# A change to a kernel

A Trainium2 kernel in Tile. Each change is traced through the code before it is run; then its result is given, and at the end why.

## The inputs

The reference program's inputs, by name, type and shape:

~~~text
x: float32 [4, 64, 64, 96]
L0_conv_in_proj_w: float32 [384, 96]
L0_conv_conv_w: float32 [192, 1, 3, 3]
L0_conv_conv_b: float32 [192]
L0_conv_x_proj_weight: float32 [4, 38, 192]
L0_conv_dt_projs_weight: float32 [4, 192, 6]
L0_conv_dt_projs_bias: float32 [4, 192]
L0_conv_A_logs: float32 [768, 16]
L0_conv_Ds: float32 [768]
L0_conv_ln_gamma: float32 [192]
L0_conv_ln_beta: float32 [192]
L0_conv_out_proj_w: float32 [96, 192]
L1_conv_in_proj_w: float32 [384, 96]
L1_conv_conv_w: float32 [192, 1, 3, 3]
L1_conv_conv_b: float32 [192]
L1_conv_x_proj_weight: float32 [4, 38, 192]
L1_conv_dt_projs_weight: float32 [4, 192, 6]
L1_conv_dt_projs_bias: float32 [4, 192]
L1_conv_A_logs: float32 [768, 16]
L1_conv_Ds: float32 [768]
L1_conv_out_norm_g: float32 [192]
L1_conv_out_norm_b: float32 [192]
L1_conv_out_proj_w: float32 [96, 192]
L2_attn_Wqkv: float32 [96, 288]
L2_attn_bqkv: float32 [288]
L2_attn_Wff: float32 [96, 96]
L2_attn_bff: float32 [96]
L2_ffn_W1: float32 [384, 96]
L2_ffn_b1: float32 [384]
L2_ffn_W2: float32 [96, 384]
L2_ffn_b2: float32 [96]
L3_attn_Wqkv: float32 [96, 288]
L3_attn_bqkv: float32 [288]
L3_attn_Wff: float32 [96, 96]
L3_attn_bff: float32 [96]
L3_ffn_W1: float32 [384, 96]
L3_ffn_b1: float32 [384]
L3_ffn_W2: float32 [96, 384]
L3_ffn_b2: float32 [96]
~~~

## The kernel

This version passes the check below. Lines that stand in the diff are not repeated here, as marked.

~~~python
from contextlib import ExitStack
import numpy as np
import concourse.bass as bass
import concourse.tile as tile
from concourse import mybir
from concourse._compat import with_exitstack
F32 = mybir.dt.float32
F16 = mybir.dt.float16
# ... lines 9 to 18 stand in the diff
E = 192
# ... lines 20 to 32 stand in the diff
LN_EXP = "natural_log_exp_and_others"
SQRT_HALF = 0.7071067811865476
def scan_view(t, k, c):
    part, half = t.ap[0], t.ap[1]
    if k == 0:
        off, steps = TC * c, (HW, 1)
    elif k == 1:
        off, steps = ROWS * c, (1, HW)
    elif k == 2:
        off, steps = L - 1 - TC * c, (-HW, -1)
# ... lines 43 to 48 stand in the diff
    return t.rearrange("p h (r w) -> p h r w", w=HW)
class Consts:
    def __init__(self, nc, pool, a):
        def load(name, shape):
# ... lines 53 to 316 stand in the diff
    wp = ctx.enter_context(tc.tile_pool(name="tw", bufs=1))
    raw_p = ctx.enter_context(tc.tile_pool(name="traw", bufs=2))
    big = ctx.enter_context(tc.tile_pool(name="tbig", bufs=2))
    cp = ctx.enter_context(tc.tile_pool(name="tchunk", bufs=3))
    p_a = ctx.enter_context(tc.tile_pool(name="tp_a", bufs=3, space=PSUM))
    p_h = ctx.enter_context(tc.tile_pool(name="tp_h", bufs=3, space=PSUM))
    p_kv = ctx.enter_context(tc.tile_pool(name="tp_kv", bufs=2, space=PSUM))
    def quantised(name, shape, back=False):
        raw = raw_p.tile(shape, F32, name="raw" + ("b" if back else ""))
        nc.sync.dma_start(raw, a[name])
        q = wp.tile(shape, FP8, name=name + "q")
        nc.vector.tensor_copy(q, raw, saturate=False)
        if not back:
            return q
        f = wp.tile(shape, F32, name=name + "f")
        nc.vector.tensor_copy(f, q)
        return f
    def load(name, shape, at=0):
        t = wp.tile([at + shape[0]] + shape[1:], F32, name=name)
        nc.sync.dma_start(t[at : at + shape[0]], a[name])
        return t
    ws = {}
    for pre in layers:
        ws[pre] = {
            "kv": load(pre + "attn_kv", [C + 1, 2 * C]),
            "q_t": load(pre + "attn_q_t", [C, C + 1]),
            "ff": load(pre + "attn_Wff", [C, C]),
            "bff": load(pre + "attn_bff", [1, C], at=C),
            "w1": quantised(pre + "ffn_W1", [C, HID]),
            "b1": quantised(pre + "ffn_b1", [128, NF], back=True),
            "w2": quantised(pre + "ffn_W2", [128, NF, C]),
            "b2": quantised(pre + "ffn_b2", [C, 1], back=True),
        }
    def layernorm(t, cut, out, **quant):
        mu = p_a.tile([128, TC], F32, name="pa")
        nc.tensor.matmul(mu[:C], cst.mean_c, t[:, cut], start=True, stop=True)
        tcn = cp.tile([C, TC], F32, name="tcn")
        nc.vector.tensor_tensor(tcn, mu[:C], t[:, cut], ALU.subtract)
        sq = cp.tile([C, TC], F32, name="sq")
        nc.scalar.activation(sq, tcn, AF.Square)
        var = p_a.tile([128, TC], F32, name="pa")
        nc.tensor.matmul(var[:C], cst.mean_c, sq, start=True, stop=True)
        ln = cp.tile([C, TC], F32, name="ln")
        r = cp.tile([C, TC], F32, name="r")
        neg_rsqrt(nc, cst, var[:C], ln, r, sq)
        nc.vector.tensor_tensor(out, tcn, r, ALU.mult, **quant)
    def attention(t, w):
        tn = big.tile([C + 1, L], F32, name="tn")
        nc.gpsimd.memset(tn[C : C + 1, :], 1.0)
        vk_ps = p_kv.tile([C, C], F32, name="vk_ps")
        for c in range(NC):
            layernorm(t, slice(c * TC, (c + 1) * TC), tn[:C, c * TC : (c + 1) * TC])
            for g in range(TC // 256):
                kv_ps = p_h.tile([128, TC], F32, name="ph")
                kv_ps = kv_ps[:, : 4 * C].rearrange("p (s m) -> p s m", s=2)
                first = c * TC + g * 256
                for s in range(2):
                    nc.tensor.matmul(
                        kv_ps[:, s],
                        tn[:, first + s * 128 : first + (s + 1) * 128],
                        w["kv"],
                        start=True,
                        stop=True,
                    )
                kv = cp.tile([128, 2, 2 * C], F32, name="kv")
                nc.scalar.copy(kv, kv_ps)
                for s in range(2):
                    nc.tensor.matmul(
                        vk_ps,
                        kv[:, s, C:],
                        kv[:, s, :C],
                        start=first + s == 0,
                        stop=first + 256 == L and s == 1,
                    )
        vk = cp.tile([C, C], F32, name="vk")
        nc.vector.tensor_tensor(vk, vk_ps, cst.mask, ALU.mult)
        m_ps = p_kv.tile([C, C], F32, name="vk_ps")
        nc.tensor.matmul(m_ps, vk, w["ff"], start=True, stop=True)
        m1 = cp.tile([C, C], F32, name="m1")
        nc.vector.tensor_copy(m1, m_ps)
        m_ps = p_kv.tile([C + 1, C], F32, name="vk_ps")
        nc.tensor.matmul(m_ps, w["q_t"], m1, start=True, stop=True)
        m2 = cp.tile([C + 1, C], F32, name="m2")
        nc.vector.tensor_copy(m2, m_ps)
        nc.vector.tensor_tensor(m2[C : C + 1], m2[C : C + 1], w["bff"][C : C + 1], ALU.add)
        for c in range(NC):
            cut = slice(c * TC, (c + 1) * TC)
            o = p_a.tile([128, TC], F32, name="pa")
            nc.tensor.matmul(o[:C], m2, tn[:, cut], start=True, stop=True)
            nc.vector.tensor_tensor(t[:, cut], t[:, cut], o[:C], ALU.add)
    def ffn(t, w):
        for c in range(NC):
            cut = slice(c * TC, (c + 1) * TC)
            xq = cp.tile([C, TC], FP8, name="xq")
            layernorm(t, cut, xq, saturate=False)
            h16 = cp.tile([128, NF, TC], F16, name="h16")
            for f in range(NF):
                h_ps = p_h.tile([128, TC], F32, name="ph")
                nc.tensor.matmul(
                    h_ps, w["w1"][:, f * 128 : (f + 1) * 128], xq, start=True, stop=True
                )
                nc.scalar.copy(h16[:, f], h_ps)
                nc.vector.tensor_scalar(
                    h16[:, f], h16[:, f], w["b1"][:, f : f + 1], 0.0, ALU.add, ALU.max
                )
            hq = cp.tile([128, NF, TC], FP8, name="hq")
            nc.vector.tensor_copy(hq, h16, saturate=False)
            o = p_a.tile([128, TC], F32, name="pa")
            for f in range(NF):
                nc.tensor.matmul(o[:C], w["w2"][:, f], hq[:, f], start=f == 0, stop=f == NF - 1)
            o16 = cp.tile([C, TC], F16, name="o16")
            nc.scalar.copy(o16, o[:C])
            nc.vector.tensor_scalar_add(o16, o16, w["b2"])
            nc.vector.tensor_tensor(t[:, cut], t[:, cut], o16, ALU.add)
# ... lines 431 to 437 stand in the diff
        nc.sync.dma_start(x_out[b], t)
def body(tc, a, out):
    nc = tc.nc
# ... lines 441 to 480 stand in the diff
        a[p + "kv"] = wb[:, C:]
        a[p + "q_t"] = wb[:, :C].T
        a[p + "Wff"] = i[p + "Wff"]
        a[p + "bff"] = i[p + "bff"][None]
        p = n + "ffn_"
        a[p + "W1"] = i[p + "W1"].T
        a[p + "b1"] = i[p + "b1"].reshape(NF, 128).T
        a[p + "W2"] = i[p + "W2"].T.reshape(NF, 128, C).transpose(1, 0, 2)
        a[p + "b2"] = i[p + "b2"][:, None]
    return {k: np.ascontiguousarray(v) for k, v in a.items()}
def kernel(**inputs):
    import concourse.bacc as bacc
    from concourse.bass_utils import run_bass_kernel_spmd as run
    inputs = {k: np.asarray(v) for k, v in inputs.items()}
    arrays = {f"in_{k}": v for k, v in {**laid_out(inputs), **constants()}.items()}
    nc = bacc.Bacc("TRN2", target_bir_lowering=False, num_devices=1)
    a = {
        k[3:]: nc.dram_tensor(k, v.shape, mybir.dt.from_np(v.dtype), kind="ExternalInput").ap()
        for k, v in arrays.items()
    }
    out = nc.dram_tensor("out", (B, C, L), F32, kind="ExternalOutput").ap()
    with tile.TileContext(nc) as tc:
# ... lines 503 to 506 stand in the diff
~~~

## The check

Each version is built for the chip and then run in the instruction-level simulator with its race detector on. The run must end, and the outputs must be finite and agree with the reference within bounds. A version can fail by a data race, a semaphore race, a deadlock, NaN or inf, wrong values, a read of memory that it has not written, or a refusal by the build. The simulator fills memory that was never written with NaN and refuses most reads of bytes that still belong to an earlier tile. Tile gives a tile its slot at its first write; tiles of one tag take their slots in the order in which the code first writes them, while other ready work may be reordered; a deadlock over slots is found when the kernel is built.

## Change 1, to the kernel above

~~~diff
--- before.py
+++ after.py
@@ -9,10 +9,10 @@
 FP8 = mybir.dt.float8e5
 AF = mybir.ActivationFunctionType
 ALU = mybir.AluOpType
-AX = mybir.AxisListType
 PSUM = bass.MemoryType.PSUM
 DRAM = bass.MemoryType.DRAM
 B = 4
+NP = B // 2
 HW = 64
 L = HW * HW
 C = 96
@@ -20,13 +20,14 @@
 NS = 16
 R = 6
 K = 4
+G = 2 * K
 PAD = HW + 2
 TC = 512
 NC = L // TC
 ROWS = TC // HW
-EG = 8
-NJ = C // EG
-JG = 4
+EB = 24
+NEB = E // EB
+XD = 2 * NS + R + 1
 HID = 384
 NF = HID // 128
 EPS = 1e-5
@@ -43,6 +44,8 @@
     else:
         off, steps = L - 1 - ROWS * c, (-1, -HW)
     return bass.AP(t.tensor, t.offset + off, [part, half, [steps[0], ROWS], [steps[1], HW]])
+def view(t, off, *dims):
+    return bass.AP(t.tensor, t.offset + off, [t.ap[0]] + [list(d) for d in dims])
 def rows(t):
     if len(t.shape) == 2:
         return t.rearrange("p (r w) -> p r w", w=HW)
@@ -53,264 +56,470 @@
             t = pool.tile(shape, F32, name=name)
             nc.sync.dma_start(t, a[name])
             return t
-        self.rep = load("rep", [C, NJ, 128])
-        self.sel = load("sel", [128, C + NJ - 1])
+        self.rep = load("rep", [128, 128])
+        self.perm = load("perm", [128, K, 128])
+        self.gmask = load("gmask", [128, G])
         self.group = load("group", [C, C])
         self.mask = load("mask", [C, C])
-        self.mean_e = pool.tile([C, C], F32, name="mean_e")
-        nc.vector.memset(self.mean_e, 1.0 / E)
+        self.one_row = load("one_row", [XD, 1])
         self.mean_c = pool.tile([C, C], F32, name="mean_c")
         nc.vector.memset(self.mean_c, 1.0 / C)
         self.eps = pool.tile([128, 1], F32, name="eps")
         nc.vector.memset(self.eps, EPS)
-        self.one = pool.tile([128, 1], F32, name="one")
-        nc.vector.memset(self.one, 1.0)
 def neg_rsqrt(nc, cst, var, ln, r, sq):
-    nc.scalar.activation(ln, var, AF.Ln, bias=cst.eps[:C])
+    nc.scalar.activation(ln, var, AF.Ln, bias=cst.eps[: var.shape[0]])
     nc.scalar.activation(r, ln, AF.Exp, scale=-0.5)
     nc.scalar.activation(sq, r, AF.Square, scale=SQRT_HALF)
     nc.vector.scalar_tensor_tensor(sq, var, EPS, sq, ALU.add, ALU.mult)
     nc.vector.scalar_tensor_tensor(r, sq, 1.5, r, ALU.subtract, ALU.mult)
-@with_exitstack
-def ssm_layer(ctx: ExitStack, tc, cst, a, pre, x_in, x_out):
-    nc = tc.nc
-    wp = ctx.enter_context(tc.tile_pool(name=pre + "w", bufs=1))
-    big = ctx.enter_context(tc.tile_pool(name=pre + "big", bufs=1))
-    cp = ctx.enter_context(tc.tile_pool(name=pre + "chunk", bufs=1))
-    sp = ctx.enter_context(tc.tile_pool(name=pre + "scan", bufs=4))
-    small = ctx.enter_context(tc.tile_pool(name=pre + "small", bufs=2))
-    dp = ctx.enter_context(tc.tile_pool(name=pre + "dram", bufs=3, space=DRAM))
-    p_da = ctx.enter_context(tc.tile_pool(name=pre + "p_da", bufs=3, space=PSUM))
-    p_y = ctx.enter_context(tc.tile_pool(name=pre + "p_y", bufs=2, space=PSUM))
-    p_two = ctx.enter_context(tc.tile_pool(name=pre + "p_two", bufs=1, space=PSUM))
-    p_one = ctx.enter_context(tc.tile_pool(name=pre + "p_one", bufs=1, space=PSUM))
-    in_w = wp.tile([C, 2 * E], F32, name="in_w")
-    nc.sync.dma_start(in_w, a[pre + "in_proj_w"])
-    taps = wp.tile([C, 9, E], F32, name="taps")
-    nc.sync.dma_start(taps, a[pre + "conv_w"].unsqueeze(0).broadcast_to([C, 9, E]))
-    conv_b = wp.tile([C, 2], F32, name="conv_b")
-    nc.sync.dma_start(conv_b, a[pre + "conv_b"])
-    dt_b = wp.tile([C, K, 2], F32, name="dt_b")
-    nc.sync.dma_start(dt_b, a[pre + "dt_projs_bias"])
-    ds_k = wp.tile([C, 2, K], F32, name="ds_k")
-    nc.sync.dma_start(ds_k, a[pre + "Ds"])
-    gam = wp.tile([C, 2], F32, name="gam")
-    nc.sync.dma_start(gam, a[pre + "gamma"])
-    bet = wp.tile([C, 2], F32, name="bet")
-    nc.sync.dma_start(bet, a[pre + "beta"])
-    out_w = wp.tile([C, 2, C], F32, name="out_w")
-    nc.sync.dma_start(out_w, a[pre + "out_proj_w"])
-    a_col = wp.tile([128, K, 2, NJ], F32, name="a_col")
-    nc.sync.dma_start(a_col, a[pre + "A_logs"])
-    xp_t = wp.tile([C, K, 2, R + 2 * NS], F32, name="xp_t")
-    nc.sync.dma_start(xp_t, a[pre + "x_proj_t"])
-    xp_dt = wp.tile([R, K, E], F32, name="xp_dt")
-    nc.sync.dma_start(xp_dt, a[pre + "x_proj_dt"])
-    dt_w = wp.tile([R, K, E], F32, name="dt_w")
-    nc.sync.dma_start(dt_w, a[pre + "dt_projs_weight"])
-    nc.vector.tensor_tensor(
-        taps, taps, in_w[:, :E].unsqueeze(1).broadcast_to([C, 9, E]), ALU.mult
-    )
-    nc.scalar.activation(a_col, a_col, AF.Exp)
-    nc.vector.tensor_scalar_mul(a_col, a_col, -1.0)
-    ds = wp.tile([C, 2], F32, name="ds")
-    nc.vector.tensor_reduce(ds, ds_k, AX.X, ALU.add)
-    bc_w = wp.tile([C, K, 2, 2, 128], F32, name="bc_w")
-    dl_w = wp.tile([C, K, 2, E], F32, name="dl_w")
-    for k in range(K):
+class Phase:
+    def __init__(self, pre, pair, x_in, x_out):
+        self.pre, self.pair, self.x_in, self.x_out = pre, pair, x_in, x_out
+class Scans:
+    def __init__(self, tc, ctx, cst, a):
+        nc = self.nc = tc.nc
+        self.tc, self.cst, self.a = tc, cst, a
+        def pool(name, bufs, **space):
+            return ctx.enter_context(tc.tile_pool(name=name, bufs=bufs, **space))
+        self.dram = pool("stage", 2, space=DRAM)
+        self.keep = pool("keep", 2)
+        self.units = pool("units", 2)
+        self.p_a = pool("p_a", 2, space=PSUM)
+        self.p_y = pool("p_y", 2, space=PSUM)
+        self.p_bg = pool("p_bg", 2, space=PSUM)
+    def bank(self):
+        return self.p_bg.tile([128, TC], F32, name="bg")
+    def prepare(self, ph):
+        nc, cst, a, pre = self.nc, self.cst, self.a, ph.pre
+        ph.gs = self.keep.tile([C, 2, 2], F32, name="gs", bufs=3)
+        ph.delta = [self.dram.tile([G, E, TC], F32, name="delta", bufs=2 * NC) for _ in range(NC)]
+        ph.du = [self.dram.tile([G, E, TC], F32, name="du", bufs=2 * NC) for _ in range(NC)]
+        ph.bc = [self.dram.tile([G, 2 * NS, TC], F32, name="bc", bufs=2 * NC) for _ in range(NC)]
+        ph.ud = self.dram.tile([C, 2, HW, 2, 64], F32, name="ud")
+        ph.y = self.dram.tile([G, 64, NEB, 8, 8, EB], F32, name="y")
+        x = ph.x_in[ph.pair]
+        with self.tc.tile_pool(name="prep", bufs=1) as wp:
+            def load(name, shape, at=0):
+                t = wp.tile([at + shape[0]] + shape[1:], F32, name=name)
+                nc.sync.dma_start(t[at:], a[pre + name])
+                return t
+            xp = load("x_proj", [C, K, 2, XD])
+            dt_w = load("dt_w", [R + 1, K, E], at=2 * NS)
+            conv_b = load("conv_b", [C, 2])
+            ds = load("Ds", [C, 2, K])
+            dsum = wp.tile([C, 2], F32, name="dsum")
+            nc.vector.tensor_reduce(dsum, ds, mybir.AxisListType.X, ALU.add)
+            yield
+            st = wp.tile([C, 2, 8, 6], F32, name="st")
+            with self.tc.tile_pool(name="stats", bufs=2) as rp:
+                for hl in range(8):
+                    raw = rp.tile([C, 8, 2, 64], F32, name="raw")
+                    nc.sync.dma_start(raw, x[:, hl * 8 : hl * 8 + 8])
+                    for i in range(2):
+                        nc.vector.bn_stats(st[:, i, hl], raw[:, :, i])
+                    yield
+            for i in range(2):
+                mv = wp.tile([C, 2], F32, name="mv")
+                nc.vector.bn_aggr(mv, st[:, i].rearrange("p c s -> p (c s)"))
+                ps = self.bank()
+                nc.tensor.matmul(ps[:C, :1], cst.group, mv[:, 0:1], start=True, stop=True)
+                gs = ph.gs[:, i]
+                nc.vector.tensor_copy(gs[:, 0:1], ps[:C, :1])
+                d = wp.tile([C, 1], F32, name="d")
+                nc.vector.tensor_tensor(d, mv[:, 0:1], gs[:, 0:1], ALU.subtract)
+                nc.vector.scalar_tensor_tensor(d, d, d, mv[:, 1:2], ALU.mult, ALU.add)
+                ps = self.bank()
+                nc.tensor.matmul(ps[:C, :1], cst.group, d, start=True, stop=True)
+                ln = wp.tile([C, 2], F32, name="ln")
+                neg_rsqrt(nc, cst, ps[:C, :1], ln[:, 0:1], gs[:, 1:2], ln[:, 1:2])
+                nc.vector.tensor_scalar_mul(gs[:, 1:2], gs[:, 1:2], -1.0)
+                yield
+            for i in range(2):
+                xc = wp.tile([C, 2, L], F32, name="xc")
+                yield from self.convolve(ph, i, x, xc, conv_b, dsum)
+                with self.tc.tile_pool(name="steps", bufs=2) as sp:
+                    for c in range(NC):
+                        for k in range(K):
+                            yield from self.steps(ph, sp, xc, xp, dt_w, i, k, c)
+    def convolve(self, ph, i, x, xc, conv_b, dsum):
+        nc, a, pre = self.nc, self.a, ph.pre
+        with self.tc.tile_pool(name="conv", bufs=1) as cp:
+            in_w = cp.tile([C, E], F32, name="in_w")
+            nc.sync.dma_start(in_w, a[pre + "in_proj_w"][:, :E])
+            taps = cp.tile([C, 9, E], F32, name="taps")
+            nc.sync.dma_start(taps, a[pre + "conv_w"].unsqueeze(0).broadcast_to([C, 9, E]))
+            nc.vector.tensor_tensor(
+                taps, taps, in_w.unsqueeze(1).broadcast_to([C, 9, E]), ALU.mult
+            )
+            xn = cp.tile([C, PAD, PAD], F32, name="xn")
+            for edge in (xn[:, 0, :], xn[:, PAD - 1, :], xn[:, 1 : PAD - 1, 0], xn[:, 1 : PAD - 1, PAD - 1]):
+                nc.vector.memset(edge, 0.0)
+            for hl in range(8):
+                raw = cp.tile([C, 8, 8, 8], F32, name="rawi", bufs=2)
+                nc.sync.dma_start(
+                    raw.rearrange("c a h w -> c a (h w)"), x[:, hl * 8 : hl * 8 + 8, i]
+                )
+                yield
+                nc.vector.tensor_scalar(
+                    view(xn, (1 + hl) * PAD + 1, (1, 8), (8 * PAD, 8), (8, 8)),
+                    raw,
+                    ph.gs[:, i, 0:1],
+                    ph.gs[:, i, 1:2],
+                    ALU.subtract,
+                    ALU.mult,
+                )
+            for c in range(NC):
+                for h in range(2):
+                    yield
+                    ps = self.bank()
+                    for tap in range(9):
+                        dy, dx = divmod(tap, 3)
+                        nc.tensor.matmul(
+                            rows(ps[:C]),
+                            taps[:, tap, h * C : (h + 1) * C],
+                            xn[:, ROWS * c + dy : ROWS * (c + 1) + dy, dx : dx + HW],
+                            start=tap == 0,
+                            stop=tap == 8,
+                        )
+                    nc.scalar.activation(
+                        xc[:, h, c * TC : (c + 1) * TC], ps[:C], AF.Silu, bias=conv_b[:, h : h + 1]
+                    )
+            for h in range(2):
+                yield
+                xu = cp.tile([C, PAD, PAD], F32, name="xn")
+                for hl in range(8):
+                    nc.scalar.activation(
+                        view(xu, hl * 512, (64, 8), (8, 8), (1, 8)),
+                        view(xc, h * L + hl * HW, (1, 8), (8 * HW, 8), (8, 8)),
+                        AF.Copy,
+                        scale=dsum[:, h : h + 1],
+                    )
+                nc.sync.dma_start(ph.ud[:, h, :, i], view(xu, 0, (64, HW), (1, 64)))
+    def steps(self, ph, sp, xc, xp, dt_w, i, k, c):
+        nc, cst = self.nc, self.cst
+        g = 2 * k + i
+        u = scan_view(xc, k, c)
+        ps = self.bank()
         for h in range(2):
-            nc.vector.tensor_copy(
-                bc_w[:, k, h].rearrange("p m (n e) -> p (m n) e", e=EG),
-                xp_t[:, k, h, R:].unsqueeze(2).broadcast_to([C, 2 * NS, EG]),
-            )
-            ps = p_one.tile([128, TC], F32, name="ps1")
+            nc.tensor.matmul(rows(ps[:XD]), xp[:, k, h], u[:, h], start=h == 0, stop=h == 1)
+        xd = sp.tile([XD, TC], F32, name="xd")
+        nc.scalar.activation(xd, ps[:XD], AF.Identity, bias=cst.one_row)
+        yield
+        nc.sync.dma_start(ph.bc[c][g], xd[: 2 * NS])
+        delta = sp.tile([C, 2, TC], F32, name="dl")
+        raw = []
+        for m in range(2):
+            ps = self.bank()
             nc.tensor.matmul(
-                ps[:C, :E], xp_dt[:, k, h * C : (h + 1) * C], dt_w[:, k, :], start=True, stop=True
-            )
-            nc.scalar.copy(dl_w[:, k, h], ps[:C, :E])
-    stats_of = {}
-    def conv(b):
-        xn = big.tile([C, PAD, PAD], F32, name="xn")
-        nc.gpsimd.memset(xn[:, 0, :], 0.0)
-        nc.gpsimd.memset(xn[:, PAD - 1, :], 0.0)
-        nc.gpsimd.memset(xn[:, 1 : PAD - 1, 0], 0.0)
-        nc.gpsimd.memset(xn[:, 1 : PAD - 1, PAD - 1], 0.0)
-        st = small.tile([C, NC, 6], F32, name="st")
-        for c in range(NC):
-            mid = xn[:, 1 + ROWS * c : 1 + ROWS * (c + 1), 1 : 1 + HW]
-            nc.sync.dma_start(mid, rows(x_in[b, :, c * TC : (c + 1) * TC]))
-            nc.vector.bn_stats(st[:, c, :], mid)
-        mv = small.tile([C, 2], F32, name="mv")
-        nc.vector.bn_aggr(mv, st.rearrange("p c s -> p (c s)"))
-        ps = p_one.tile([128, TC], F32, name="ps1")
-        nc.tensor.matmul(ps[:C, :1], cst.group, mv[:, 0:1], start=True, stop=True)
-        gs = small.tile([C, 2], F32, name="gs", bufs=3)
-        nc.vector.tensor_copy(gs[:, 0:1], ps[:C, :1])
-        d = small.tile([C, 1], F32, name="d")
-        nc.vector.tensor_tensor(d, mv[:, 0:1], gs[:, 0:1], ALU.subtract)
-        nc.vector.scalar_tensor_tensor(d, d, d, mv[:, 1:2], ALU.mult, ALU.add)
-        ps = p_one.tile([128, TC], F32, name="ps1")
-        nc.tensor.matmul(ps[:C, :1], cst.group, d, start=True, stop=True)
-        ln = small.tile([C, 2], F32, name="ln")
-        neg_rsqrt(nc, cst, ps[:C, :1], ln[:, 0:1], gs[:, 1:2], ln[:, 1:2])
-        nc.vector.tensor_scalar_mul(gs[:, 1:2], gs[:, 1:2], -1.0)
-        stats_of[b] = gs
-        for c in range(NC):
-            mid = xn[:, 1 + ROWS * c : 1 + ROWS * (c + 1), 1 : 1 + HW]
-            nc.vector.tensor_scalar(mid, mid, gs[:, 0:1], gs[:, 1:2], ALU.subtract, ALU.mult)
-        xc = big.tile([C, 2, L], F32, name="xc")
-        for c in range(NC):
+                ps[:C], dt_w[2 * NS :, k, m * C : (m + 1) * C], xd[2 * NS :], start=True, stop=True
+            )
+            raw.append(ps)
+        yield
+        for m in range(2):
+            nc.scalar.activation(delta[:, m], raw[m][:C], AF.Softplus)
+        yield
+        du = sp.tile([C, 2, TC], F32, name="du_sb")
+        nc.vector.tensor_tensor(rows(du), rows(delta), u, ALU.mult)
+        nc.sync.dma_start(ph.delta[c][g].rearrange("(h q) t -> q h t", h=2), delta)
+        yield
+        nc.sync.dma_start(ph.du[c][g].rearrange("(h q) t -> q h t", h=2), du)
+    def start_phase(self, ph):
+        nc = self.nc
+        ph.a_col = self.keep.tile([128, E], F32, name="a_col")
+        nc.sync.dma_start(ph.a_col, self.a[ph.pre + "A_logs"])
+        nc.scalar.activation(ph.a_col, ph.a_col, AF.Exp)
+        nc.vector.tensor_scalar_mul(ph.a_col, ph.a_col, -1.0)
+        ph.carry = self.keep.tile([128, E], F32, name="carry")
+    def start_chunk(self, ph, c):
+        nc = self.nc
+        if c == 0:
+            self.start_phase(ph)
+        ph.b = self.units.tile([128, TC], F32, name="b")
+        nc.sync.dma_start(ph.b, ph.bc[c][:, :NS])
+        ph.c_next = self.units.tile([128, TC], F32, name="c", bufs=1)
+        nc.sync.dma_start(ph.c_next, ph.bc[c][:, NS:])
+    def weights(self, ph):
+        ph.cw = []
+        for l1 in range(4):
+            cw = self.units.tile([128, 32, 4 * G], F32, name="cw", bufs=4)
+            for t in range(4):
+                b, m = divmod(t, 2)
+                self.nc.gpsimd.tensor_tensor(
+                    view(cw, t, (256, 4), (32, 8), (4, G)),
+                    view(ph.c_next, 256 * b + 64 * l1 + 8 * m, (16, 4), (1, 8), (0, G)),
+                    view(self.cst.gmask, 0, (0, 4), (0, 8), (1, G)),
+                    ALU.mult,
+                )
+            ph.cw.append(cw)
+    class Unit:
+        def __init__(self, ph, c, eb):
+            self.ph, self.c, self.eb = ph, c, eb
+    def load(self, u):
+        nc, ph = self.nc, u.ph
+        u.h = self.units.tile([128, EB, TC], F32, name="h")
+        u.dl = []
+        for s in range(EB // 8):
+            dl = self.units.tile([128, 2, TC], F32, name="dlt", bufs=2)
+            src = ph.delta[u.c].rearrange("g (i r) t -> r g i t", r=4)
+            first = (u.eb * EB + s * 8) // 4
+            for r in range(4):
+                nc.sync.dma_start(dl[32 * r : 32 * r + G], src[r, :, first : first + 2])
+            u.dl.append(dl)
+            for q in range(2):
+                e = s * 8 + q * 4
+                at = u.eb * EB + e
+                nc.sync.dma_start(
+                    u.h[:, e : e + 4].rearrange("p e t -> p (e t)"),
+                    ph.du[u.c][:, at : at + 4]
+                    .rearrange("g e t -> g (e t)")
+                    .unsqueeze(1)
+                    .broadcast_to([G, NS, 4 * TC]),
+                )
+    def times_b(self, u):
+        b = u.ph.b
+        for q in range(EB // 4):
+            h = u.h[:, 4 * q : 4 * q + 4]
+            self.nc.gpsimd.tensor_tensor(h, h, b.unsqueeze(1).broadcast_to([128, 4, TC]), ALU.mult)
+    def scan(self, u, n):
+        nc, ph = self.nc, u.ph
+        a = self.p_a.tile([128, 2, TC], F32, name="a")
+        for j in range(2):
+            e = 2 * n + j
+            part = slice(32 * (e % 4), 32 * (e % 4) + G)
+            nc.tensor.matmul(
+                a[:, j], self.cst.rep[part], u.dl[e // 8][part, (e % 8) // 4], start=True, stop=True
+            )
+        for j in range(2):
+            at = u.eb * EB + 2 * n + j
+            nc.scalar.activation(a[:, j], a[:, j], AF.Exp, scale=ph.a_col[:, at : at + 1])
+        for j in range(2):
+            e = 2 * n + j
+            at = u.eb * EB + e
+            nc.vector.tensor_tensor_scan(
+                u.h[:, e],
+                a[:, j],
+                u.h[:, e],
+                0.0 if u.c == 0 else ph.carry[:, at : at + 1],
+                ALU.mult,
+                ALU.add,
+            )
+        if n == EB // 2 - 1 and u.c < NC - 1:
+            at = u.eb * EB
+            nc.scalar.copy(ph.carry[:, at : at + EB], u.h[:, :, TC - 1])
+    def contract(self, u, q):
+        nc, ph = self.nc, u.ph
+        l1, half = divmod(q, 2)
+        y = self.p_y.tile([128, TC], F32, name="y_ps")
+        for s in range(4):
+            l2 = half * 4 + s
+            for j in range(4):
+                nc.tensor.matmul(
+                    y[32 * j : 32 * j + 32, s * 4 * EB : (s + 1) * 4 * EB],
+                    u.cw[l1][:, 8 * j + l2],
+                    view(u.h, 64 * l1 + 16 * j + l2, (256, 2), (8, 2), (TC, EB)),
+                    start=True,
+                    stop=True,
+                )
+        if half == 0:
+            u.d = self.units.tile([128, 4, 8, EB], F32, name="d")
+        nc.scalar.copy(
+            u.d[:, :, half * 4 : half * 4 + 4].rearrange("p t l e -> p l t e"),
+            y[:, : 16 * EB].rearrange("p (l t e) -> p l t e", l=4, t=4),
+        )
+        if half == 0:
+            return
+        for t in range(4):
+            b, m = divmod(t, 2)
+            dst = ph.y[:, u.c * 8 : u.c * 8 + 8, u.eb, 4 * b + l1].rearrange(
+                "g (j m) l e -> m j g (l e)", m=2
+            )[m]
+            nc.sync.dma_start(dst, u.d[t::4, t].rearrange("p l e -> p (l e)"))
+    def finish(self, ph):
+        nc, cst, a, pre = self.nc, self.cst, self.a, ph.pre
+        x, x_out = ph.x_in[ph.pair], ph.x_out[ph.pair]
+        with self.tc.tile_pool(name="fin", bufs=1) as fp:
+            in_w = fp.tile([C, E], F32, name="in_w")
+            nc.sync.dma_start(in_w, a[pre + "in_proj_w"][:, E:])
+            out_w = fp.tile([C, 2, C], F32, name="out_w")
+            nc.sync.dma_start(out_w, a[pre + "out_proj_w"])
+            gam = fp.tile([128, E], F32, name="gam")
+            nc.sync.dma_start(gam, a[pre + "gamma"].broadcast_to([128, E]))
+            bet = fp.tile([128, E], F32, name="bet")
+            nc.sync.dma_start(bet, a[pre + "beta"].broadcast_to([128, E]))
+            for hp in range(4):
+                for wb in range(2):
+                    yield from self.finish_slice(ph, fp, x, x_out, in_w, out_w, gam, bet, hp, wb)
+    def finish_slice(self, ph, fp, x, x_out, in_w, out_w, gam, bet, hp, wb):
+        nc, cst = self.nc, self.cst
+        s = fp.tile([128, 8, E], F32, name="s")
+        ud = fp.tile([C, 2, 8, 128], F32, name="ud_f")
+        xs = fp.tile([C, 8, 128], F32, name="xs")
+        for hi in range(2):
+            at = (2 * hp + hi) * 8 + 4 * wb
+            nc.sync.dma_start(
+                ud[:, :, 4 * hi : 4 * hi + 4],
+                ph.ud[:, :, at : at + 4].rearrange("c h a i p -> c h a (i p)"),
+            )
+            nc.sync.dma_start(
+                xs[:, 4 * hi : 4 * hi + 4], x[:, at : at + 4].rearrange("c a i p -> c a (i p)")
+            )
+        for eh in range(2):
+            ys = []
+            for k in range(K):
+                h0, w0 = (2 * hp, 4 * wb) if k < 2 else (6 - 2 * hp, 4 - 4 * wb)
+                n1, f1, n2, f2 = (2, h0, 4, w0) if k % 2 == 0 else (4, w0, 2, h0)
+                t = fp.tile([128, n1, NEB // 2, n2 * EB], F32, name="yk", bufs=5)
+                for i in range(2):
+                    for l in range(n1):
+                        nc.sync.dma_start(
+                            t[64 * i : 64 * i + 64, l],
+                            ph.y[
+                                2 * k + i, :, eh * 4 : eh * 4 + 4, f1 + l, f2 : f2 + n2
+                            ].rearrange("p b l e -> p b (l e)"),
+                        )
+                ys.append(t)
+                yield
+            for hi in range(2):
+                ps = self.bank()
+                for k, t in enumerate(ys):
+                    s1, s2 = NEB // 2 * (4 if k % 2 == 0 else 2) * EB, EB
+                    sh, sw = (s1, s2) if k % 2 == 0 else (s2, s1)
+                    off = hi * sh if k < 2 else (1 - hi) * sh + 3 * sw
+                    sb = (4 if k % 2 == 0 else 2) * EB
+                    nc.tensor.matmul(
+                        ps[:, : 4 * C].rearrange("p (w b e) -> p w b e", w=4, b=NEB // 2),
+                        cst.perm[:, k],
+                        view(t, off, (sw if k < 2 else -sw, 4), (sb, NEB // 2), (1, EB)),
+                        start=k == 0,
+                        stop=False,
+                    )
+                for w in range(4):
+                    nc.tensor.matmul(
+                        ps[:, w * C : (w + 1) * C],
+                        ud[:, eh, 4 * hi + w],
+                        cst.perm[:C, 0, :C],
+                        start=False,
+                        stop=w == 3,
+                    )
+                nc.scalar.copy(
+                    s[:, 4 * hi : 4 * hi + 4, eh * C : (eh + 1) * C],
+                    ps[:, : 4 * C].rearrange("p (w e) -> p w e", w=4),
+                )
+                yield
+        st = fp.tile([128, 8, 6], F32, name="st_f")
+        mv = fp.tile([128, 8, 2], F32, name="mv_f")
+        for i in range(8):
+            nc.vector.bn_stats(st[:, i], s[:, i])
+            nc.vector.bn_aggr(mv[:, i], st[:, i])
+        yield
+        ln = fp.tile([128, 8], F32, name="ln_f")
+        r = fp.tile([128, 8], F32, name="r_f")
+        sq = fp.tile([128, 8], F32, name="sq_f")
+        neg_rsqrt(nc, cst, mv[:, :, 1], ln, r, sq)
+        nc.vector.tensor_scalar_mul(r, r, -1.0)
+        yield
+        for i in range(8):
+            nc.vector.tensor_scalar(
+                s[:, i], s[:, i], mv[:, i, 0:1], r[:, i : i + 1], ALU.subtract, ALU.mult
+            )
+        yield
+        nc.vector.tensor_tensor(s, s, gam.unsqueeze(1).broadcast_to([128, 8, E]), ALU.mult)
+        nc.vector.tensor_tensor(s, s, bet.unsqueeze(1).broadcast_to([128, 8, E]), ALU.add)
+        xm = fp.tile([C, 8, 128], F32, name="xm")
+        for i in range(2):
+            cut = (slice(None), slice(None), slice(64 * i, 64 * i + 64))
+            nc.vector.tensor_scalar(
+                xm[cut], xs[cut], ph.gs[:, i, 0:1], ph.gs[:, i, 1:2], ALU.subtract, ALU.mult
+            )
+        yield
+        z = fp.tile([128, 8, E], F32, name="z")
+        for two in range(4):
+            ps = self.bank()
+            for q in range(2):
+                nc.tensor.matmul(
+                    ps[:, q * E : (q + 1) * E], xm[:, 2 * two + q], in_w, start=True, stop=True
+                )
+            nc.scalar.activation(
+                z[:, 2 * two : 2 * two + 2].rearrange("p w e -> p (w e)"), ps[:, : 2 * E], AF.Silu
+            )
+            yield
+        nc.vector.tensor_tensor(s, s, z, ALU.mult)
+        yield
+        for hi in range(2):
+            yt = fp.tile([C, 2, TC], F32, name="yt")
             for h in range(2):
-                ps = p_one.tile([128, TC], F32, name="ps1")
-                for tap in range(9):
-                    dy, dx = divmod(tap, 3)
+                ps = self.bank()
+                for w in range(4):
                     nc.tensor.matmul(
-                        rows(ps[:C]),
-                        taps[:, tap, h * C : (h + 1) * C],
-                        xn[:, ROWS * c + dy : ROWS * (c + 1) + dy, dx : dx + HW],
-                        start=tap == 0,
-                        stop=tap == 8,
+                        ps[:C, w * 128 : (w + 1) * 128],
+                        s[:, 4 * hi + w, h * C : (h + 1) * C],
+                        cst.perm[:, 0],
+                        start=True,
+                        stop=True,
                     )
-                nc.scalar.activation(
-                    xc[:, h, c * TC : (c + 1) * TC], ps[:C], AF.Silu, bias=conv_b[:, h : h + 1]
-                )
-        return xc
-    def chunk_inputs(xc, k, c):
-        u = scan_view(xc, k, c)
-        bc_ps = p_two.tile([128, 2, TC], F32, name="ps2")
-        for m in range(2):
+                nc.scalar.copy(yt[:, h], ps[:C])
+                yield
+            o = self.bank()
             for h in range(2):
-                nc.tensor.matmul(
-                    rows(bc_ps[:, m]), bc_w[:, k, h, m], u[:, h], start=h == 0, stop=h == 1
-                )
-        bc = cp.tile([128, 2, TC], F32, name="bc", bufs=2)
-        nc.scalar.copy(bc, bc_ps)
-        raw = p_two.tile([128, 2, TC], F32, name="ps2")
-        for m in range(2):
-            for h in range(2):
-                nc.tensor.matmul(
-                    rows(raw[:C, m]),
-                    dl_w[:, k, h, m * C : (m + 1) * C],
-                    u[:, h],
-                    start=h == 0,
-                    stop=h == 1,
-                )
-        top = cp.tile([C, 2, TC], F32, name="t0")
-        e = cp.tile([C, 2, TC], F32, name="t1")
-        ln = cp.tile([C, 2, TC], F32, name="t2")
-        w = cp.tile([C, 2, TC], F32, name="t3")
-        for m in range(2):
-            nc.scalar.activation(top[:, m], raw[:C, m], AF.Relu, bias=dt_b[:, k, m : m + 1])
-            nc.scalar.activation(e[:, m], raw[:C, m], AF.Abs, bias=dt_b[:, k, m : m + 1])
-        nc.scalar.activation(e, e, AF.Exp, scale=-1.0)
-        nc.scalar.activation(ln, e, AF.Ln, bias=cst.one[:C])
-        nc.scalar.activation(w, e, AF.Identity, bias=cst.one[:C])
-        nc.vector.scalar_tensor_tensor(w, w, -1.0, e, ALU.add, ALU.subtract)
-        nc.gpsimd.tensor_tensor(ln, ln, w, ALU.subtract)
-        delta = cp.tile([C, 2, TC], F32, name="delta", bufs=2)
-        nc.gpsimd.tensor_tensor(delta, top, ln, ALU.add)
-        du = cp.tile([C, 2, TC], F32, name="du")
-        for h in range(2):
-            nc.vector.tensor_tensor(rows(du[:, h]), rows(delta[:, h]), u[:, h], ALU.mult)
-        scratch = dp.tile([2, C, TC], F32, name="scratch")
-        nc.sync.dma_start(scratch.rearrange("h q t -> q h t"), du)
-        return bc, delta, scratch
-    def scan_chunk(k, c, bc, delta, scratch, carry, xc, y):
-        src = scratch.rearrange("h (e j) t -> h e j t", j=NJ)
-        for h in range(2):
-            y_ps = p_y.tile([128, TC], F32, name="y_ps")
-            for j in range(NJ):
-                if j % JG == 0:
-                    dur = cp.tile([128, JG, TC], F32, name="dur", bufs=3)
-                    nc.sync.dma_start(
-                        dur.rearrange("p j t -> p (j t)"),
-                        src[h, :, j : j + JG, :]
-                        .rearrange("e j t -> e (j t)")
-                        .unsqueeze(0)
-                        .broadcast_to([NS, EG, JG * TC]),
-                    )
-                da = p_da.tile([128, TC], F32, name="da")
-                nc.tensor.matmul(da, cst.rep[:, j], delta[:, h], start=True, stop=True)
-                nc.scalar.activation(da, da, AF.Exp, scale=a_col[:, k, h, j : j + 1])
-                st = sp.tile([128, TC], F32, name="st")
-                nc.vector.tensor_tensor(st, dur[:, j % JG], bc[:, 0], ALU.mult)
-                col = carry[:, h, j : j + 1]
-                nc.vector.tensor_tensor_scan(
-                    st, da, st, 0.0 if c == 0 else col, ALU.mult, ALU.add
-                )
-                if c < NC - 1:
-                    nc.scalar.copy(col, st[:, TC - 1 : TC])
-                nc.vector.tensor_tensor(st, st, bc[:, 1], ALU.mult)
-                nc.tensor.matmul(
-                    y_ps[:C],
-                    cst.sel[:, NJ - 1 - j : NJ - 1 - j + C],
-                    st,
-                    start=j == 0,
-                    stop=j == NJ - 1,
-                )
-            to = scan_view(y, k, c)[:, h]
-            if k == 0:
-                nc.vector.scalar_tensor_tensor(
-                    to, scan_view(xc, k, c)[:, h], ds[:, h : h + 1], rows(y_ps[:C]), ALU.mult, ALU.add
-                )
-            else:
-                nc.vector.tensor_tensor(to, to, rows(y_ps[:C]), ALU.add)
-    def finish(b, xc, y):
-        gs = stats_of.pop(b)
-        for c in range(NC):
-            cut = slice(c * TC, (c + 1) * TC)
-            xr = cp.tile([C, TC], F32, name="xr", bufs=2)
-            nc.sync.dma_start(xr, x_in[b, :, cut])
-            nc.vector.tensor_scalar(xr, xr, gs[:, 0:1], gs[:, 1:2], ALU.subtract, ALU.mult)
-            z_ps = p_two.tile([128, 2, TC], F32, name="ps2")
-            for h in range(2):
-                nc.tensor.matmul(
-                    z_ps[:C, h], in_w[:, E + h * C : E + (h + 1) * C], xr, start=True, stop=True
-                )
-            nc.scalar.activation(xc[:, :, cut], z_ps[:C], AF.Silu)
-        for c in range(NC):
-            cut = slice(c * TC, (c + 1) * TC)
-            xr = cp.tile([C, TC], F32, name="xr", bufs=2)
-            nc.sync.dma_start(xr, x_in[b, :, cut])
-            mu = p_one.tile([128, TC], F32, name="ps1")
-            for h in range(2):
-                nc.tensor.matmul(mu[:C], cst.mean_e, y[:, h, cut], start=h == 0, stop=h == 1)
-            yc = cp.tile([C, 2, TC], F32, name="t0")
-            for h in range(2):
-                nc.vector.tensor_tensor(yc[:, h], mu[:C], y[:, h, cut], ALU.subtract)
-            sq = cp.tile([C, 2, TC], F32, name="t1")
-            nc.scalar.activation(sq, yc, AF.Square)
-            var = p_one.tile([128, TC], F32, name="ps1")
-            for h in range(2):
-                nc.tensor.matmul(var[:C], cst.mean_e, sq[:, h], start=h == 0, stop=h == 1)
-            ln = cp.tile([C, 2, TC], F32, name="t2")
-            r = cp.tile([C, 2, TC], F32, name="t3")
-            neg_rsqrt(nc, cst, var[:C], ln[:, 0], r[:, 0], ln[:, 1])
-            for h in range(2):
-                nc.vector.scalar_tensor_tensor(
-                    yc[:, h], yc[:, h], gam[:, h : h + 1], r[:, 0], ALU.mult, ALU.mult
-                )
-                nc.vector.scalar_tensor_tensor(
-                    yc[:, h], yc[:, h], bet[:, h : h + 1], xc[:, h, cut], ALU.add, ALU.mult
-                )
-            o = p_y.tile([128, TC], F32, name="y_ps")
-            for h in range(2):
-                nc.tensor.matmul(o[:C], out_w[:, h], yc[:, h], start=h == 0, stop=h == 1)
-            nc.vector.tensor_tensor(xr, xr, o[:C], ALU.add)
-            nc.scalar.dma_start(x_out[b, :, cut], xr)
-    for b in range(B):
-        xc = conv(b)
-        y = big.tile([C, 2, L], F32, name="y")
-        steps = [(k, c) for k in range(K) for c in range(NC)]
-        ahead = chunk_inputs(xc, *steps[0])
-        for i, (k, c) in enumerate(steps):
-            now = ahead
-            if i + 1 < len(steps):
-                ahead = chunk_inputs(xc, *steps[i + 1])
-            if c == 0:
-                carry = small.tile([128, 2, NJ], F32, name="carry")
-            scan_chunk(k, c, *now, carry, xc, y)
-        finish(b, xc, y)
+                nc.tensor.matmul(o[:C], out_w[:, h], yt[:, h], start=h == 0, stop=h == 1)
+            xo = fp.tile([C, TC], F32, name="xo")
+            nc.vector.tensor_tensor(
+                xo, o[:C], xs[:, 4 * hi : 4 * hi + 4].rearrange("c w p -> c (w p)"), ALU.add
+            )
+            at = (2 * hp + hi) * 8 + 4 * wb
+            nc.sync.dma_start(
+                x_out[:, at : at + 4].rearrange("c a i p -> c (a i p)"), xo
+            )
+            yield
+    def run(self, phases):
+        def behind(p):
+            if p > 0:
+                yield from self.finish(phases[p - 1])
+            if p + 1 < len(phases):
+                yield from self.prepare(phases[p + 1])
+        units = [
+            self.Unit(ph, c, eb) for ph in phases for c in range(NC) for eb in range(NEB)
+        ]
+        per = NC * NEB
+        slots = EB // 2
+        def fetch(u):
+            if u.eb == 0:
+                self.start_chunk(u.ph, u.c)
+            self.load(u)
+            self.times_b(u)
+        for _ in self.prepare(phases[0]):
+            pass
+        fetch(units[0])
+        self.weights(units[0].ph)
+        rate = 1.5
+        due = 0.0
+        rest = iter(())
+        for at, u in enumerate(units):
+            if at % per == 0:
+                rest = behind(at // per)
+                due = 0.0
+            for n in range(slots):
+                self.scan(u, n)
+                if n == 0:
+                    u.cw = u.ph.cw if u.eb or at == 0 else None
+                if at and n < 8:
+                    self.contract(units[at - 1], n)
+                if n == 8 and at and u.eb == 0:
+                    self.weights(u.ph)
+                    u.cw = u.ph.cw
+                if n == 8 and at + 1 < len(units):
+                    if (at + 2) % per == 1 % per:
+                        for _ in rest:
+                            pass
+                    fetch(units[at + 1])
+                due += rate
+                while due >= 1.0:
+                    next(rest, None)
+                    due -= 1.0
+        for q in range(8):
+            self.contract(units[-1], q)
+        for _ in self.finish(phases[-1]):
+            pass
 @with_exitstack
 def token_layers(ctx: ExitStack, tc, cst, a, layers, x_in, x_out):
     nc = tc.nc
@@ -431,7 +640,7 @@
     nc.scalar.preload_act_table_set(LN_EXP)
     for b in range(B):
         t = big.tile([C, L], F32, name="t")
-        nc.sync.dma_start(t, x_in[b])
+        nc.sync.dma_start(t.rearrange("c (a p) -> c a p", p=64), x_in[b // 2, :, :, b % 2])
         for pre in layers:
             attention(t, ws[pre])
             ffn(t, ws[pre])
@@ -441,40 +650,51 @@
     with ExitStack() as ctx:
         cst = Consts(nc, ctx.enter_context(tc.tile_pool(name="const", bufs=1)), a)
         dram = ctx.enter_context(tc.tile_pool(name="dram", bufs=1, space=DRAM))
-        x1 = dram.tile([B, C, L], F32, name="x1")
-        x2 = dram.tile([B, C, L], F32, name="x2")
-        ssm_layer(tc, cst, a, "L0_", a["x"], x1)
-        ssm_layer(tc, cst, a, "L1_", x1, x2)
+        x1 = dram.tile([NP, C, HW, 2, 64], F32, name="x1")
+        x2 = dram.tile([NP, C, HW, 2, 64], F32, name="x2")
+        phases = [Phase("L0_", p, a["x"], x1) for p in range(NP)]
+        phases += [Phase("L1_", p, x1, x2) for p in range(NP)]
+        with ExitStack() as inner:
+            Scans(tc, inner, cst, a).run(phases)
         token_layers(tc, cst, a, ["L2_", "L3_"], x2, out)
 def constants():
     p = np.arange(128)
     q = np.arange(C)
-    chan = (p % EG) * NJ
-    rep = (q[:, None, None] == chan[None, None, :] + np.arange(NJ)[None, :, None])
-    sel = np.arange(C + NJ - 1)[None, :] == (chan + NJ - 1)[:, None]
+    rep = (p[:, None] % 32 == p[None, :] // NS).astype(np.float32)
+    gmask = p[:, None] // NS == np.arange(G)[None, :]
+    image, hi, lo = p // 64, p // 8 % 8, p % 8
+    perm = np.stack(
+        [
+            p[None, :] == (64 * image + i)[:, None]
+            for i in (8 * hi + lo, 8 * lo + hi, 63 - 8 * hi - lo, 63 - 8 * lo - hi)
+        ],
+        axis=1,
+    )
     group = (q[:, None] // 3 == q[None, :] // 3) / 3.0
     mask = (q[:, None] // 16 == q[None, :] // 16) * 0.25
-    named = {"rep": rep, "sel": sel, "group": group, "mask": mask}
+    one_row = (np.arange(XD) == XD - 1)[:, None]
+    named = {"rep": rep, "gmask": gmask, "perm": perm, "group": group, "mask": mask, "one_row": one_row}
     return {k: np.ascontiguousarray(v.astype(np.float32)) for k, v in named.items()}
 def laid_out(i):
-    a = {"x": i["x"].reshape(B, L, C).transpose(0, 2, 1)}
+    x = i["x"].reshape(NP, 2, 8, 8, 8, 8, C)
+    a = {"x": x.transpose(0, 6, 3, 5, 1, 2, 4).reshape(NP, C, HW, 2, 64)}
     for n, gamma, beta in (("L0_", "ln_gamma", "ln_beta"), ("L1_", "out_norm_g", "out_norm_b")):
         p = n + "conv_"
         a[n + "in_proj_w"] = i[p + "in_proj_w"].T
         a[n + "conv_w"] = i[p + "conv_w"].reshape(E, 9).T
         a[n + "conv_b"] = i[p + "conv_b"].reshape(2, C).T
-        a[n + "dt_projs_bias"] = i[p + "dt_projs_bias"].reshape(K, 2, C).transpose(2, 0, 1)
         a[n + "Ds"] = i[p + "Ds"].reshape(K, 2, C).transpose(2, 1, 0)
-        a[n + "gamma"] = i[p + gamma].reshape(2, C).T
-        a[n + "beta"] = i[p + beta].reshape(2, C).T
+        a[n + "gamma"] = i[p + gamma][None]
+        a[n + "beta"] = i[p + beta][None]
         a[n + "out_proj_w"] = i[p + "out_proj_w"].T.reshape(2, C, C).transpose(1, 0, 2)
-        a[n + "A_logs"] = (
-            i[p + "A_logs"].reshape(K, 2, EG, NJ, NS).transpose(4, 2, 0, 1, 3).reshape(128, K, 2, NJ)
-        )
+        logs = i[p + "A_logs"].reshape(K, 1, E, NS).transpose(0, 1, 3, 2)
+        a[n + "A_logs"] = np.broadcast_to(logs, (K, 2, NS, E)).reshape(128, E)
         xp = i[p + "x_proj_weight"]
-        a[n + "x_proj_t"] = xp.reshape(K, R + 2 * NS, 2, C).transpose(3, 0, 2, 1)
-        a[n + "x_proj_dt"] = xp[:, :R].transpose(1, 0, 2)
-        a[n + "dt_projs_weight"] = i[p + "dt_projs_weight"].transpose(2, 0, 1)
+        xp = np.concatenate([xp[:, R:], xp[:, :R], np.zeros((K, 1, E), xp.dtype)], axis=1)
+        a[n + "x_proj"] = xp.reshape(K, XD, 2, C).transpose(3, 0, 2, 1)
+        bias = i[p + "dt_projs_bias"].reshape(K, 1, E)
+        dt_w = np.concatenate([i[p + "dt_projs_weight"].transpose(0, 2, 1), bias], axis=1)
+        a[n + "dt_w"] = dt_w.transpose(1, 0, 2)
     for n in ("L2_", "L3_"):
         p = n + "attn_"
         wb = np.concatenate([i[p + "Wqkv"], i[p + "bqkv"][None]], axis=0)
@@ -503,4 +723,5 @@
         body(tc, a, out)
     r = run(nc, [arrays], core_ids=[0])
     got = r.results[0]["out"]
-    return got.transpose(0, 2, 1).reshape(B, HW, HW, C)
+    got = got.reshape(B, C, 8, 8, 8, 8)
+    return got.transpose(0, 4, 2, 5, 3, 1).reshape(B, HW, HW, C)
~~~

### Trace

1. Hunks in order.
 - Constants: adds `NP`, `G=8`, `EB=24`, `NEB=8`, `XD=39`, and drops `AX`.
 - `view` is added. `Consts` gets new `rep`, `perm`, `gmask`, `one_row`.
 - `ssm_layer` is replaced by `Phase` and `Scans`: DRAM tags `delta`, `du`, `bc`, `ud`, `y`; pools `keep`, `units`, `prep`, `stats`, `conv`, `steps`, `fin`; PSUM pools `p_a`, `p_y`, `p_bg`.
 - `run` interleaves scans, contraction and a background generator.
 - `token_layers` reads `x_in[b // 2, :, :, b % 2]`.
 - `body`, `constants`, `laid_out` and the final transpose follow the new layout.

2. PSUM. `a` is [128, 2, 512] F32, 4 KiB, two banks, with bufs 2: four banks. `p_y` has two and `p_bg` two. The total is eight, exactly the supply. `steps` holds two `bg` banks in `raw`. The earlier `ps` is last read by the `xd` activation, which precedes both, so the slots turn over. No cycle appears.

3. SBUF at its widest in `convolve`, in bytes per partition.
 - `units`: h 98304, dlt 8192, cw 16384, d 6144, b 4096, c 2048 = 135168.
 - const: 512+2048+32+384+384+384+4+4 = 3752. `keep`: 1536+1536+48 = 3120.
 - `prep`: xc 32768, xp 1248, dt_w 3072, small ones 452 = 37540.
 - `conv`: 768+6912+17424+4096 = 29200.
 - Sum 208780. The Trainium skill's SBUF page gives about 208 KiB usable. The remaining bytes, about 4,000, cover padding of the roughly fifteen small tiles. `fin` is about 53 KiB in place of 66740, so it fits.

4. Projection operands. `xd` rows 0..15 are B, 16..31 C, 32..37 dt, and 38 is zero plus `one_row`, hence 1. `dt_w` loads at partition 32 with seven rows, the last the bias. Both matmul operands start at 32 and have 7 rows. `AF.Softplus` then yields delta. Whether that function has a table the Trainium skill does not say; it remains a small risk.

5. Scan operands. For e = 0, 3, 23, `part` starts at 0, 96, 96. `load` writes `dl[32*r : 32*r+8]` for all four r, so every row read is written. `e // 8` is 0, 0, 2 and `(e % 8)//4` is 0, 0, 1. The two matmuls of one n use different row tiles. Does that collide in PSUM? `a[:, 0]` and `a[:, 1]` are whole banks apart, so no bank is shared.

6. Contraction indices. The `cw` element is 256j + 32·l2 + 4g + t; as `cw[l1][:, 8*j+l2]` its column is 4g+t. `h` is read at 64·l1+16j+l2+256b+8m, and `c_next` at the same token. `d[t::4, t]` picks the matching diagonal, 32 rows. The outputs use four column tiles in disjoint quadrants, each with `start=True` and no accumulation; 4×96 = 384 columns fit a bank. The destination is `ph.y[:, c*8+2j+m, eb, 4*b+l1, l2]`. Thus dimension 3 of `y` is 4b+l1.

7. Spatial layout. Input order is (hl, wl, i, hh, wh). In `convolve` the view lands on row 1+hl+8hh and column 1+wl+8wh. The `ud` export inverts this with strides (1,8), (512,8), (8,8). These agree.

8. Drain of background work. `(at + 2) % per == 1 % per` holds for at = 63, before `fetch(units[64])`. The next phase's delta, du and bc are therefore emitted before they are read.

9. Now the other end of a phase: is everything in `y` written before `finish` reads it? At at = 64, `rest = behind(1)` and `due = 0.0`. The last unit of phase 0, unit 63 (c=7, eb=7), is contracted only during this trip, by `self.contract(units[at - 1], n)` for n = 0..7. An even q returns at `if half == 0: return`; the `y` DMAs come at q = 1, 3, 5, 7 for l1 = 0, 1, 2, 3.

10. Count the `next(rest, None)` calls with `rate = 1.5`: n=0 one (due left .5), n=1 two, n=2 one, n=3 two, n=4 one, n=5 two, n=6 one, n=7 two. Cumulative: 1, 3, 4, 6, 7, 9, 10, 12.
 `finish` has no yield of its own before `finish_slice`. There, each eh yields four times for k and twice for hi. Calls 1 to 6 are therefore eh=0, and call 7 is eh=1, k=0.

11. First slice, hp=0, wb=0. With eh=0 the slice `eh * 4 : eh * 4 + 4` is eb 0..3, written by units 56..59 and earlier, so it is complete.
 Call 7 (n=4) takes eb 4..7, k=0: n1=2, f1=0, dimension 3 = 0, 1. These need l1 = 0, 1, emitted at q = 1 and 3. This one is safe.

12. Call 8 runs in n=5, after q=5. k=1 gives `(n1, f1, n2, f2) = (4, 0, 2, 0)`, so `f1 + l` runs 0..3. Index 3 means b=0, l1=3, whose DMA is emitted only at q=7, in n=7. The read covers all 64 rows of dimension 1, including rows 56..63 for c=7, and eb=7. Those bytes have no writer emitted yet.
 Call 9, same n: k=2, h0=6, dimension 3 = 6, 7; index 7 is again l1=3. Call 10 (n=6): k=3, indices 4..7, index 7 missing too.

13. Can Tile's ordering rescue it? Tile orders accesses from the traced sequence. A read traced before the write is a write-after-read pair, so the write of l1=3 is held behind the read rather than the reverse. No line waits for the contraction before `rest` begins. The final phase is different: all eight `contract(units[-1], q)` calls precede its `finish`.

14. What do the bytes hold? `y` is in pool `stage`, and phase 0's `y` is the first there. Rows 56..63, eb 7, index 3 were written by no earlier unit, since each unit writes only its own eb and c. They are unwritten memory, filled with NaN. The DMA into `yk` reads them; let past, they would spread NaN over whole columns in the perm matmul. For later phases the reused slot would give an old tile's bytes.

15. Remaining places, briefly. `perm` matmuls cover 384 columns with start on k=0, and the `ud` matmuls add into the same columns: consistent. `carry` is copied at n=11, before the next chunk's scan of that eb reads it. Phases 1 and 2 repeat the early read at at=128 and 192.

16. Weighing. The early read of `ph.y` at at=64, n=5 is fixed by program order on every schedule, and precedes any output. Softplus and shape rules are only possible concerns. The expected failure is a read of never-written DRAM, showing either as a refused read or as NaN downstream; the read itself comes first.

Verdict before the run: it reads memory that it has not written, or goes out of bounds (chance of passing: 7 in 100).

### Result

The version produced NaN or inf.

~~~text
NonfiniteError: y_121 has 384 nan elements, 3.125%
~~~

## Trying a fix

Step 12 found this: call 8 reads `ph.y` with k=1, l=3 before q=7 writes it. One such read is 64×4×48 = 12288 elements; rows 56..63 of eb 7 are 8×48 = 384, the message's 3.125%. Background calls must begin after the eight contractions.

~~~diff
--- before.py
+++ after.py
@@ -513,5 +513,6 @@
                             pass
                     fetch(units[at + 1])
-                due += rate
+                if at % per or n >= 8:
+                    due += rate
                 while due >= 1.0:
                     next(rest, None)
~~~

At at=64, 128 and 192 no background call precedes `contract(units[at - 1], 7)`, so every `y` write is traced before `finish` reads it. Each phase loses 12 of 1152 calls; `finish` yields 216 times and `prepare` about 320, and the drain stays. Pools and tags are unchanged. What remains is a changed schedule and any value fault that the NaN hid in `finish_slice` or the second layer. Chance of passing: 87 in 100.

The patched version passed the check.

The run confirms that holding back the background calls cures the fault; it was not run on a chip. "Background calls must begin after the eight contractions" is too strong: calls 1 to 7 were safe. The guard also holds at `at` = 0, where no unit is contracted, so `prepare` of phase 1 waits needlessly. Each phase gives up the overlap with its first eight slots. The k=3 load has the same counts as k=1.

## Why change 1 failed

The rule is Tile's, not a line of the code: it orders accesses by the traced sequence, so a read traced before its write never waits for it. Before the change, `finish(b, xc, y)` stood after the loop over `scan_chunk`, which protected the reads of `y`. The simulator's NaN fill exposes the early read. A chip would read whatever DRAM held there, so its output would be harmed (not run).

The trace in hindsight. The forecast named the right fault, though the result was classed as NaN or inf and not, as in the verdict, as a read of unwritten memory. Steps 9 to 13 decided it.

Step 14 is false in "For later phases the reused slot would give an old tile's bytes": phase 1's `y` has fresh bytes too, and its unwritten bytes would also be NaN.

The Softplus doubt of step 4 and the space sum of step 3 (208780, recounted) are settled for the simulator by the patched version, which keeps both.

To carry over. When a consumer generator is interleaved with a producer delayed by one unit, count its steps at the boundary and check that the last producer's store is traced before the first read of it.
